# A change to a kernel

A Trainium2 kernel in raw Bass. Each change is traced through the code before it is run; then its result is given, and at the end why.

## The inputs

The reference program's inputs, by name, type and shape:

~~~text
x: float32 [8, 1024, 128]
adj: float32 [8, 1024, 1024]
L0_gnn_W1: float32 [5, 128, 256]
L0_gnn_b1: float32 [5, 256]
L0_gnn_W2: float32 [5, 256, 128]
L0_gnn_b2: float32 [5, 128]
L0_gnn_fusion_w: float32 [5]
L1_gnn_epsilon: float32 []
L1_gnn_W1: float32 [128, 512]
L1_gnn_b1: float32 [512]
L1_gnn_rms_weight: float32 [512]
L1_gnn_W2: float32 [512, 128]
L1_gnn_b2: float32 [128]
L2_gnn_gamma: float32 [128]
L2_gnn_beta: float32 [128]
L2_gnn_W_self: float32 [128, 128]
L2_gnn_W_neigh: float32 [128, 128]
L3_gnn_W: float32 [128, 128]
L3_gnn_b: float32 [128]
~~~

## The kernel

This version passes the check below. Parts that the changes do not touch are left out, as marked.

~~~python
from contextlib import ExitStack
import numpy as np
import concourse.bass as bass
from concourse import mybir
B, N, D, HID = 8, 1024, 128, 512
P = 128
NB = N // P
HB = NB // 2
HALF = N // 2
KH = HID // P
G0, T0, S0 = 5, 2, 32
E0 = 256
N0 = 25
XS = 3
RS = 4
GROUPS = [list(range(25)), [0, 1, 2, 3, 4, 5, 6, 7, 8], [0, 9, 10, 11, 12, 13, 14], [6, 7, 8, 12, 13, 14],
# ... lines 17 to 21 left out
AX = mybir.AxisListType
def cnt(graph, per_graph, c):
    return graph * per_graph + c
def need(eng, sem, value):
    if isinstance(value, int) and value <= 0:
        return
    eng.wait_ge(sem, value)
def build(nc, t_in, out):
    x_d, adjT_d = t_in["x"], t_in["adjT"]
    x0_d = nc.dram_tensor("x_layer0", (T0, P, D), F32).ap()
    with ExitStack() as ctx:
        def sb(name, shape, dt=F32, where=ctx):
            return where.enter_context(nc.sbuf_tensor(name, shape, dt))
        def sem(name):
            return ctx.enter_context(nc.semaphore(name))
        def bank(name):
            return ctx.enter_context(nc.psum_tensor(name, [P, HALF], F32))
        acc12 = [bank("acc12_0"), bank("acc12_1")]
        acc3 = [bank("acc3_0"), bank("acc3_1")]
        hid = [bank("hid_0"), bank("hid_1")]
        turn = bank("turn")
        mlp = bank("mlp")
        p1_bank = [turn, mlp]
        X = sb("X", [P, XS * N])
        raw = sb("raw", [P, RS, N])
        rowsum = sb("rowsum", [P, N])
        v1H, v1L = sb("v1H", [P, N], F32R), sb("v1L", [P, N], F32R)
# ... lines 49 to 51 left out
        xn = sb("xn", [P, HALF])
        fT = sb("fT", [P, HALF])
        t = [sb("t_0", [P, HALF]), sb("t_1", [P, HALF])]
        t1 = [sb("t1_0", [P, HALF]), sb("t1_1", [P, HALF])]
# ... lines 56 to 74 stand in the diff
        def small(name, *shape):
            return {k: [sb(f"{name}_{k}_{g}", [P, *shape]) for g in range(2)] for k in ln}
        mv, negmean, veps = small("mv", HB, 2), small("negmean", HB), small("veps", HB)
        rstd, shift = small("rstd", HB), small("shift", HB)
        tick = sb("tick", [P, 2])
        junk = sb("junk", [P, HID], mybir.dt.bfloat16)
# ... lines 81 to 87 left out
        dsafe = sb("dsafe", [P, 16])
        dpow = sb("dpow", [P, 16])
        sc_b = sb("sc_b", [P, 16])
        sc_p = sb("sc_p", [P, 16])
# ... lines 92 to 113 stand in the diff
            fsum = sb0("fsum", [P, 2])
            cw = sb0("cw", [P, G0])
            st0 = sb0("st0", [P, T0, 6])
            mv0 = sb0("mv0", [P, T0, 2])
            ve0 = sb0("ve0", [P, T0])
            rs0 = sb0("rs0", [P, T0])
            dg0 = sb0("dg0", [P, 4, T0 * G0])
            di0 = sb0("di0", [P, T0 * G0])
            wself = sb0("wself", [P, D])
            epsI = sb0("epsI", [P, P])
            b1r2 = sb0("b1r2", [2, HID])
            b1hi = sb0("b1hi", [2, HID], F32R)
            b1lo = sb0("b1lo", [2, HID])
        adjL = sb("adjL", [P, 2 * NB * N], F32R)
        l0_in, l0_w, w_in, const_ready = sem("l0_in"), sem("l0_w"), sem("w_in"), sem("const_ready")
# ... lines 129 to 137 stand in the diff
        summed = sem("summed")
        sc_kept = sem("scales_kept")
        rs_mm, deg_steps, deg_pow = sem("rs_mm"), sem("deg_steps"), sem("deg_pow")
        ln_steps = {k: sem(k + "_steps") for k in ln}
        pow_done = {k: sem(k + "_pow") for k in ln}
        ln_rstd = {k: sem(k + "_rstd") for k in ln}
        relu_done = {k: sem(k + "_relu") for k in ("ln1", "ln2a", "ln3")}
        vH = {k: sem(f"v{k}_hi") for k in (1, 2, 3)}
        vL = {k: sem(f"v{k}_lo") for k in (1, 2, 3)}
        xb2 = sem("x_plus_b2")
        a1_mm, a2_mm = sem("a1_mm"), sem("a2_mm")
        a3_tile = sem("a3_tile")
        agg_copied, nb_copied, o_copied = sem("agg_copied"), sem("nb_copied"), sem("o_copied")
        agg_copied2, nb_copied2, o_copied2 = sem("agg_copied2"), sem("nb_copied2"), sem("o_copied2")
        w1_mm, turn_mm, w2_mm = sem("w1_mm"), sem("turn_mm"), sem("w2_mm")
        squared, msq, rms, weighted = sem("squared"), sem("mean_square"), sem("rms"), sem("weighted")
        silu_done, sT_copied, x1_done = sem("silu_done"), sem("sT_copied"), sem("x1_done")
        xn_steps, v2_scaled = sem("xn_steps"), sem("v2_scaled")
        xnT_mm, xnT_copied, p1_mm, p1_copied, p2_mm = (sem(s) for s in ("xnT_mm", "xnT_copied", "p1_mm", "p1_copied", "p2_mm"))
        z_done, xz_done, sp_steps, x2_done = sem("z_done"), sem("x_relu_z"), sem("softplus_steps"), sem("x2_done")
        hT_mm, hT_copied, t3_mm, v3_steps = sem("hT_mm"), sem("hT_copied"), sem("t3_mm"), sem("v3_steps")
        oT_mm, o_scaled, x3_done = sem("oT_mm"), sem("o_scaled"), sem("x3_done")
        stored = [sem("stored_0"), sem("stored_1")]
        def xcols(graph, k0, k):
            return X[:, bass.ds((graph % XS) * N + k0 * D, k * D)]
        def tile_cols(graph, j, c0, c):
            return bass.ds(((graph + 1) % 2) * (NB * N) + j * N + c0, c)
        def blk(ap, k):
            return ap[:, k * D:(k + 1) * D]
        def by_block(ap):
            return ap.rearrange("p (k d) -> p k d", d=D)
        def over_blocks(ap, k=HB):
            return ap[:, :].unsqueeze(1).broadcast_to([P, k, D])
        block = ctx.enter_context(nc.Block())
        @block.sync
        def _(sp):
            def load(c):
                for g in range(2):
# ... lines 176 to 191 stand in the diff
            def load_x0(c):
                sp.wait_ge(xm_in, cnt(c, 16, 16))
# ... lines 194 to 201 stand in the diff
                        sp.wait_ge(lo_ready, cnt(c - 1, NB, NB))
                        sp.wait_ge(rs_mm, cnt(c - 1, 1, 1))
                    sp.dma_start(raw[:, j % RS, :],
                                 adjT_d[bass.ds(c, 1), j * P:(j + 1) * P, :].rearrange("a p n -> p (a n)")
                                 ).then_inc(raw_in[j % RS], 16)
            def store(p):
                for g in range(2):
                    sp.wait_ge(x3_done, cnt(p, 2, g + 1))
                    sp.dma_start(out[bass.ds(p, 1), g * HALF:(g + 1) * HALF, :].rearrange("a (k p) d -> p (a k) d", p=P),
                                 by_block(xcols(p, g * HB, HB))).then_inc(stored[g], 16)
# ... lines 212 to 215 left out
            with sp.Fori(2, B - 1) as i:
                load(i + 1)
                store(i - 1)
            for p in range(B - 2, B):
                store(p)
            for g in range(2):
                sp.wait_ge(stored[g], 16 * B)
        @block.tensor
# ... lines 224 to 281 stand in the diff
            def phase_p(b, p):
                if p is not None:
                    for g in range(2):
                        pe.wait_ge(nb_copied if g == 0 else nb_copied2, cnt(p, 1, 1))
                        for k in range(HB):
# ... lines 287 to 305 stand in the diff
                                            False, k == HB - 1)
                        last.then_inc(a1_mm, 1)
            def phase_q(b, p):
                for s in range(NB + 3):
                    if b is not None and s < NB:
# ... lines 311 to 318 left out
                        mm(hid[s % 2][:, :], onesR[:, :], b1R[:, :], start=False, stop=True).then_inc(w1_mm, 1)
# ... lines 320 to 409 left out
            with pe.Fori(1, B) as i:
                phase_p(i, i - 1)
                phase_q(i, i - 1)
                phase_r(i, i - 1)
            phase_p(None, B - 1)
            phase_q(None, B - 1)
            phase_r(None, B - 1)
# ... lines 417 to 442 stand in the diff
                    act.wait_ge(a3_tile, cnt(c - 2, NB, j + 1))
                if j == 0 and (not isinstance(c, int) or c >= 1):
                    act.wait_ge(deg_steps, cnt(c - 1, 4, 3))
# ... lines 446 to 467 stand in the diff
                for k in range(HB):
                    last = a(blk(dst, k), xcols(graph, g * HB + k, 1), ACT.Relu, scale=rstd[kind][g][:, k:k + 1],
                             bias=shift[kind][g][:, k:k + 1])
                last.then_inc(relu_done[kind], 1)
            def v_hi(which, H, graph, g, ready, value):
                act.wait_ge(ready, value)
                a(H[:, g * HALF:(g + 1) * HALF], (t1 if which == 1 else t)[g][:, :], ACT.Copy).then_inc(vH[which], 1)
            def phase_p(b, p):
                if p is not None:
                    act.wait_ge(nb_copied2, cnt(p, 1, 1))
                    for g in range(2):
                        act.wait_ge(p1_mm, cnt(p, 2, g + 1))
                        a(z[g][:, :], p1_bank[g][:, :], ACT.Copy).then_inc(p1_copied, 1)
# ... lines 481 to 486 left out
                    for g in range(2):
                        act.wait_ge(sp_steps, cnt(p, 6, 1 + g))
                        a(z[g][:, :], z[g][:, :], ACT.Exp, scale=-1.0).then_inc(sp_steps, 1)
                    for g in range(2):
                        act.wait_ge(sp_steps, cnt(p, 6, 3 + g))
                        a(z[g][:, :], z[g][:, :], ACT.Ln, bias=1.0).then_inc(sp_steps, 1)
# ... lines 493 to 534 left out
            def phase_r(b, p, c):
# ... lines 536 to 543 left out
                if p is not None:
# ... lines 545 to 547 left out
                    a(colT[:, 0:HALF], acc3[0][:, :], ACT.Copy).then_inc(o_copied, 1)
                if b is not None:
# ... lines 550 to 552 left out
                    a(fT[:, :], hid[0][:, :], ACT.Copy).then_inc(xnT_copied, 1)
                if b is not None:
                    v_hi(2, v2H, b, 1, v2_scaled, cnt(b, 2, 2))
                if c is not None:
# ... lines 557 to 560 left out
                    for g in range(2):
                        v_hi(1, v1H, c, g, relu_done["ln1"], cnt(c, 2, g + 1))
                if b is not None:
                    act.wait_ge(xnT_mm, cnt(b, 2, 2))
                    act.wait_ge(p1_mm, cnt(b, 2, 1))
                    a(fT[:, :], hid[1][:, :], ACT.Copy).then_inc(xnT_copied, 1)
                    act.wait_ge(a2_mm, cnt(b, 2, 1))
                    if p is not None:
# ... lines 569 to 577 stand in the diff
            with act.Fori(1, B - 1) as i:
                phase_p(i, i - 1)
                phase_q(i, i - 1, i + 1)
                phase_r(i, i - 1, i + 1)
            phase_p(B - 1, B - 2)
            phase_q(B - 1, B - 2, None)
            phase_r(B - 1, B - 2, None)
            phase_p(None, B - 1)
            phase_q(None, B - 1, None)
            phase_r(None, B - 1, None)
        @block.vector
        def _(dve):
            v = nc.vector
            def setup():
                v.memset(ones[:, :], 1.0)
# ... lines 593 to 665 stand in the diff
                v.tensor_copy(onesR[:, :], ones[0:2, :].broadcast_to([2, P])).then_inc(const_ready, 1)
                dve.wait_ge(const_ready, 2)
                v.tensor_copy(epsH[:, :], epsI[:, :])
                v.tensor_tensor(b1lo[:, :], b1r2[:, :], b1hi[:, :].bitcast(F32), ALU.subtract).then_inc(const_ready, 1)
                dve.wait_ge(const_ready, 3)
                v.tensor_tensor(epsL[:, :], epsI[:, :], epsH[:, :].bitcast(F32), ALU.subtract)
                v.tensor_scalar(b1lo[:, :], b1lo[:, :], ident[0:2, 1:2], None, ALU.mult).then_inc(const_ready, 1)
                dve.wait_ge(const_ready, 4)
                v.scalar_tensor_tensor(b1R[:, :], b1hi[:, :].bitcast(F32), ident[0:2, 0:1], b1lo[:, :],
                                       ALU.mult, ALU.add).then_inc(const_ready, 1)
            def split_lo(c, j):
                dve.wait_ge(hi_ready, cnt(c, NB, j + 1))
                if j < RS and j % 2:
                    dve.wait_ge(summed, cnt(c, 2 * (NB - 1), 2 * j))
                cols = tile_cols(c, j, 0, N)
                v.tensor_tensor(adjL[:, cols], raw[:, j % RS, :], adjH[:, cols].bitcast(F32), ALU.subtract
                                ).then_inc(lo_ready, 1)
            def stats(kind, graph, g, source):
                steps = ln_steps[kind]
                v.tensor_copy(tick[:, 0:1], power[:, 0:1])
                for k in range(HB):
                    last = v.bn_stats(stat6[:, k, :], source(k))
                last.then_inc(steps, 1)
                dve.wait_ge(steps, cnt(graph, 6, 3 * g + 1))
                v.tensor_copy(tick[:, 1:2], power[:, 0:1])
                for k in range(HB):
                    last = v.bn_aggr(mv[kind][g][:, k, :], stat6[:, k, :])
                last.then_inc(steps, 1)
                dve.wait_ge(steps, cnt(graph, 6, 3 * g + 2))
                v.tensor_scalar(negmean[kind][g][:, :], mv[kind][g][:, :, 0], -1.0, None, ALU.mult)
                v.tensor_scalar(veps[kind][g][:, :], mv[kind][g][:, :, 1], 1e-5, None, ALU.add).then_inc(steps, 1)
            def v_lo(which, H, L, graph, g):
                dve.wait_ge(vH[which], cnt(graph, 2, g + 1))
                cols = slice(g * HALF, (g + 1) * HALF)
                v.tensor_tensor(L[:, cols], (t1 if which == 1 else t)[g][:, :], H[:, cols].bitcast(F32), ALU.subtract).then_inc(vL[which], 1)
            def xsrc(graph, g):
                return lambda k: xcols(graph, g * HB + k, 1)
# ... lines 703 to 814 left out
            def phase_r(b, p, c):
# ... lines 816 to 853 left out
                if b is not None:
# ... lines 855 to 857 left out
                    v.tensor_copy(colT[:, HALF:], acc12[1][:, :]).then_inc(nb_copied2, 1)
            def stats_1(c, g):
                if g == 0:
                    dve.wait_ge(x0_in, cnt(c, 16, 16))
# ... lines 862 to 872 stand in the diff
            with dve.Fori(1, B - 1) as i:
                phase_p(i, i - 1, i + 1)
                phase_q(i, i - 1, i + 1)
                phase_r(i, i - 1, i + 1)
            phase_p(B - 1, B - 2, None)
            phase_q(B - 1, B - 2, None)
            phase_r(B - 1, B - 2, None)
            phase_p(None, B - 1, None)
# ... lines 881 to 883 left out
        def _(pool):
            gp = nc.gpsimd
            def pw(dst, src, n):
                return gp.tensor_tensor(dst, src, power[:, 0:n], ALU.pow)
            def add_rows(c, j):
                for h in range(2):
                    add_half(c, j, h)
            def add_half(c, j, h):
                cols = slice(h * HALF, (h + 1) * HALF)
                if h == 0:
                    pool.wait_ge(raw_in[j % RS], cnt(c, 16 * (NB // RS), 16 * (j // RS + 1)))
                if j == 1:
                    if h == 0:
                        pool.wait_ge(raw_in[0], cnt(c, 16 * (NB // RS), 16))
                        if not isinstance(c, int) or c >= 1:
                            pool.wait_ge(rs_mm, cnt(c - 1, 1, 1))
                    first = raw[:, 0, cols]
                else:
                    pool.wait_ge(summed, cnt(c, 2 * (NB - 1), 2 * (j - 2) + h + 1))
                    first = rowsum[:, cols]
# ... lines 904 to 922 left out
            def phase_q(b, p, c):
                for s in range(NB):
                    if b is not None:
# ... lines 926 to 929 left out
                        gp.tensor_tensor(sse[:, e:e + 1], ss[:, e:e + 1], rms_eps[:, :], ALU.add).then_inc(msq, 1)
                        pool.wait_ge(msq, cnt(b, NB, s + 1))
                        pw(rrms[:, e:e + 1], sse[:, e:e + 1], 1).then_inc(rms, 1)
                    if c is not None and 1 <= s <= 2 * (RS - 1):
                        add_half(c, (s + 1) // 2, (s + 1) % 2)
                if b is not None:
                    rstd_of("ln2a", b, 0)
                    pool.wait_ge(deg_steps, cnt(b, 4, 3))
                    pw(dpow[:, :], dsafe[:, :], 2 * NB).then_inc(deg_pow, 1)
            def phase_r(b, p, c):
# ... lines 940 to 943 left out
                if c is not None:
                    for j in range(RS, NB - 2):
                        add_rows(c, j)
                    plus_b2(c)
            def plus_b2(c):
# ... lines 949 to 964 stand in the diff
            phase_r(0, None, 1)
            with pool.Fori(1, B - 1) as i:
                phase_p(i, i - 1, i + 1)
                phase_q(i, i - 1, i + 1)
                phase_r(i, i - 1, i + 1)
            phase_p(B - 1, B - 2, None)
            phase_q(B - 1, B - 2, None)
            phase_r(B - 1, B - 2, None)
            phase_p(None, B - 1, None)
def kernel(**inputs):
    import concourse.bacc as bacc
    from concourse.bass_utils import run_bass_kernel_spmd as run
    def laid(a):
# ... lines 978 to 1003 stand in the diff
    t_in = {k[3:]: nc.dram_tensor(k, a.shape, F32, kind="ExternalInput").ap() for k, a in arrays.items()}
    out = nc.dram_tensor("out", x.shape, F32, kind="ExternalOutput").ap()
    build(nc, t_in, out)
    return run(nc, [arrays], core_ids=[0]).results[0]["out"]
~~~

## The check

Each version is built for the chip and then run in the instruction-level simulator with its race detector on. The run must end, and the outputs must be finite and agree with the reference within bounds. A version can fail by a data race, a semaphore race, a deadlock, NaN or inf, wrong values, a read of memory that it has not written, or a refusal by the build. The simulator fills memory that was never written with NaN and refuses most reads of bytes that still belong to an earlier tile.

## Change 1, to the kernel above

~~~diff
--- before.py
+++ after.py
@@ -56,19 +56,19 @@
         u = [sb("u_0", [P, HALF]), sb("u_1", [P, HALF])]
         sT = sb("sT", [P, HALF])
         z = u
-        w1 = sb("w1", [P, HID])
-        w2 = sb("w2", [P, HID])
-        wneigh = sb("wneigh", [P, D])
+        weights_in = sb("weights_in", [P, 2 * HID + 2 * D])
+        w1, w2 = weights_in[:, 0:HID], weights_in[:, HID:2 * HID]
+        wneigh, w3 = weights_in[:, 2 * HID:2 * HID + D], weights_in[:, 2 * HID + D:]
         wsum = sb("wsum", [P, D])
-        w3 = sb("w3", [P, D])
         ident = sb("ident", [P, P])
         epsH, epsL = sb("epsH", [P, P], F32R), sb("epsL", [P, P], F32R)
-        wrms = sb("wrms", [P, HID])
-        b2bc, gam, bet, b3bc = sb("b2bc", [P, D]), sb("gam", [P, D]), sb("bet", [P, D]), sb("b3bc", [P, D])
+        rows_in = sb("rows_in", [P, HID + 4 * D + 1])
+        wrms = rows_in[:, 0:HID]
+        b2bc, gam, bet, b3bc = (rows_in[:, HID + k * D:HID + (k + 1) * D] for k in range(4))
+        eps = rows_in[:, HID + 4 * D:]
         b1R = sb("b1R", [2, HID], F32R)
         onesR = sb("onesR", [2, P], F32R)
         ones = sb("ones", [P, 1])
-        eps = sb("eps", [P, 1])
         power = sb("power", [P, 16])
         stat6 = sb("stat6", [P, HB, 6])
         ln = ["ln1", "ln2a", "ln2b", "ln3"]
@@ -92,22 +92,22 @@
         def sb0(name, shape, dt=F32):
             return sb(name, shape, dt, early)
         with ExitStack() as early:
-            xr = sb0("xr", [P, T0, D])
+            in0 = sb0("in0", [P, 2 * T0 * D + G0])
+            xr, adj0 = (in0[:, k * T0 * D:(k + 1) * T0 * D].rearrange("p (t d) -> p t d", d=D) for k in range(2))
+            member = in0[:, 2 * T0 * D:]
             h0 = sb0("h0", [P, T0, D])
-            adj0 = sb0("adj0", [P, T0, P])
-            member = sb0("member", [P, G0])
             ma = sb0("ma", [P, T0, G0, P])
             gt1 = sb0("gt1", [P, T0, G0 * P])
-            mask0 = sb0("mask0", [P, G0, P])
+            w0 = sb0("w0", [P, 2 * G0 * E0])
+            w10 = w0[:, 0:G0 * E0].rearrange("p (g e) -> p g e", e=E0)
+            w20 = w0[:, G0 * E0:].rearrange("p (g c d) -> p g c d", c=2, d=D)
         adjH = sb("adjH", [P, 2 * NB * N], F32R)
         with ExitStack() as early:
-            w10 = sb0("w10", [P, G0, E0])
-            w20 = sb0("w20", [P, G0, 2, D])
-            b10 = sb0("b10", [P, G0 * E0])
-            b20 = sb0("b20", [P, G0 * D])
-            h10 = sb0("h10", [P, 2, E0])
-            gt2 = sb0("gt2", [P, 2, E0])
-            o0 = sb0("o0", [P, 2, D])
+            b0 = sb0("b0", [P, G0 * (E0 + D)])
+            b10, b20 = b0[:, 0:G0 * E0], b0[:, G0 * E0:]
+            h10 = sb0("h10", [P, 2, T0 * E0])
+            gt2 = sb0("gt2", [P, 2, T0 * E0])
+            o0 = sb0("o0", [P, 2, T0 * D])
             fus = sb0("fus", [P, G0])
             fmx = sb0("fmx", [P, 2])
             fex = sb0("fex", [P, G0])
@@ -129,9 +129,12 @@
         s0_dve, s0_pool, s0_act = sem("layer0_dve"), sem("layer0_pool"), sem("layer0_act")
         s0_own = sem("layer0_dve_own")
         s0_pe, x0_stored = sem("layer0_pe"), sem("x0_stored")
+        gt1_copied = sem("gt1_copied")
         c1_mm, g2_mm, out_mm = sem("c1_mm"), sem("g2_mm"), sem("out_mm")
         c1_scaled, c1_relu, g2_copied = sem("c1_scaled"), sem("c1_relu"), sem("g2_copied")
         out_scaled, out_weighted, x0_added = sem("out_scaled"), sem("out_weighted"), sem("x0_added")
+        first_steps, first_pow, first_rstd = sem("first_steps"), sem("first_pow"), sem("first_rstd")
+        first_relu, first_hi, first_lo = sem("first_relu"), sem("first_hi"), sem("first_lo")
         raw_in = [sem(f"raw_in_{s}") for s in range(RS)]
         xm_in, x0_in = sem("x_in"), sem("x_layer0_in")
         hi_ready, lo_ready = sem("hi_ready"), sem("lo_ready")
@@ -176,16 +179,24 @@
                     need(sp, stored[g], cnt(c - XS, 16, 16) if not isinstance(c, int) or c >= XS else 0)
                 if isinstance(c, int) and c == 0:
                     load_x(c)
-                    load_tiles(c)
-                    sp.wait_ge(x0_added, T0 * G0)
-                    sp.dma_start(x0_d.rearrange("t p d -> p t d"), xr[:]).then_inc(x0_stored, 16)
+                    load_tiles(c, 0, RS)
+                    sp.dma_start(weights_in[:], t_in["weights"]).then_inc(w_in, 16)
+                    sp.dma_start(wself[:], t_in["L2_gnn_W_self"]).then_inc(w_in, 16)
+                    sp.dma_start(rows_in[:, :], t_in["rows"].partition_broadcast(P)).then_inc(w_in, 16)
+                    sp.dma_start(b1r2[:, :], t_in["L1_gnn_b1"].partition_broadcast(2)).then_inc(w_in, 16)
+                    load_tiles(c, RS, NB)
+                    load_x(1)
+                    sp.wait_ge(x0_added, G0)
+                    sp.dma_start(x0_d.rearrange("t p d -> p t d"), xr).then_inc(x0_stored, 16)
                     sp.wait_ge(x0_stored, 16)
+                elif isinstance(c, int) and c == 1:
                     load_x0(c)
+                    load_tiles(c, 0, NB)
                 else:
                     sp.wait_ge(x0_in, cnt(c - 1, 16, 16))
                     load_x(c)
                     load_x0(c)
-                    load_tiles(c)
+                    load_tiles(c, 0, NB)
             def load_x(c):
                 sp.dma_start(by_block(xcols(c, 0, NB)),
                              x_d[bass.ds(c, 1)].rearrange("a (k p) d -> p (a k) d", p=P)).then_inc(xm_in, 16)
@@ -194,8 +205,8 @@
                 sp.dma_start(xcols(c, 0, 1)[0:N0, :],
                              x0_d.rearrange("t (b n) d -> (t b) n d", n=S0)[bass.ds(c, 1), 0:N0, :]
                              .rearrange("a n d -> (a n) d")).then_inc(x0_in, 16)
-            def load_tiles(c):
-                for j in range(NB):
+            def load_tiles(c, j0, j1):
+                for j in range(j0, j1):
                     if j >= RS:
                         sp.wait_ge(lo_ready, cnt(c, NB, (j - RS) // 2 * 2 + 2))
                     elif j == 0 and (not isinstance(c, int) or c):
@@ -224,58 +235,58 @@
         def _(pe):
             mm = nc.tensor.matmul
             def layer0():
-                pe.wait_ge(const_ready, 1)
-                pe.wait_ge(s0_dve, 2)
+                pe.wait_ge(s0_dve, 1)
                 for tt in range(T0):
-                    for g in range(G0):
-                        last = mm(acc12[0][:, tt * G0 + g:tt * G0 + g + 1], ma[:, tt, g, :], ones[:, :],
-                                  start=True, stop=True)
+                    last = mm(acc12[0][:, tt * G0:(tt + 1) * G0], adj0[:, tt, :], member, start=True, stop=True)
                 last.then_inc(s0_pe, 1)
-                pe.wait_ge(s0_dve, 9)
                 pe.wait_ge(s0_act, 2)
                 for tt in range(T0):
+                    pe.wait_ge(s0_dve, 8 + tt)
                     m = ma[:, tt, :, :].rearrange("p g n -> p (g n)")
                     mm(acc3[tt][:, :], h0[:, tt, :], m[:, 0:HALF], start=True, stop=True)
-                    last = mm(hid[tt][:, 0:P], h0[:, tt, :], m[:, HALF:], start=True, stop=True)
-                last.then_inc(s0_pe, 1)
-                pe.wait_ge(l0_w, 16 * 4)
-                pe.wait_ge(s0_act, 4)
-                Q0 = T0 * G0
-                for q in range(Q0 + 2):
-                    if q < Q0:
-                        tt, g = q // G0, q % G0
-                        need(pe, c1_scaled, q - 1)
-                        mm(hid[q % 2][:, 0:E0], gt1[:, tt, g * P:(g + 1) * P], w10[:, g, :],
-                           start=True, stop=True).then_inc(c1_mm, 1)
-                    if 1 <= q <= Q0:
-                        r = q - 1
-                        tt, g = r // G0, r % G0
+                    mm(hid[tt][:, 0:P], h0[:, tt, :], m[:, HALF:], start=True, stop=True).then_inc(s0_pe, 1)
+                pe.wait_ge(l0_w, 16 * 2)
+                pe.wait_ge(gt1_copied, T0)
+                for s in range(G0 + 2):
+                    if s < G0:
+                        need(pe, c1_scaled, s - 1)
+                        for tt in range(T0):
+                            last = mm(hid[s % 2][:, tt * E0:(tt + 1) * E0], gt1[:, tt, s * P:(s + 1) * P],
+                                      w10[:, s, :], start=True, stop=True)
+                        last.then_inc(c1_mm, 1)
+                    if 1 <= s <= G0:
+                        r = s - 1
                         pe.wait_ge(c1_relu, r + 1)
                         need(pe, g2_copied, r)
-                        for c in range(2):
-                            last = mm(turn[:, c * P:(c + 1) * P], h10[:, r % 2, c * P:(c + 1) * P],
-                                      ma[:, tt, g, :], start=True, stop=True)
+                        for k in range(2 * T0):
+                            last = mm(blk(turn, k), h10[:, r % 2, k * P:(k + 1) * P], ma[:, k // 2, r, :],
+                                      start=True, stop=True)
                         last.then_inc(g2_mm, 1)
-                    if q >= 2:
-                        r = q - 2
-                        g = r % G0
+                    if s >= 2:
+                        r = s - 2
                         pe.wait_ge(g2_copied, r + 1)
                         need(pe, out_scaled, r)
-                        for c in range(2):
-                            last = mm(mlp[:, 0:D], gt2[:, r % 2, c * P:(c + 1) * P], w20[:, g, c, :],
+                        for k in range(2 * T0):
+                            tt, c = k // 2, k % 2
+                            last = mm(blk(mlp, tt), gt2[:, r % 2, k * P:(k + 1) * P], w20[:, r, c, :],
                                       start=(c == 0), stop=(c == 1))
                         last.then_inc(out_mm, 1)
+                    if s >= G0:
+                        j = s - G0 + 1
+                        pe.wait_ge(lo_ready, j + 1)
+                        a_tile(0, acc12, 1, v1H, v1L, j, False)
             def split_mm(dst, sH, sL, mH, mL, start, stop):
                 mm(dst, sH, mH, start=start, stop=False)
                 mm(dst, sH, mL, start=False, stop=False)
                 return mm(dst, sL, mH, start=False, stop=stop)
             def a_tile(graph, acc, which, H, L, j, last_stop):
-                if j % HB == 0:
+                first = 1 if which == 1 and isinstance(graph, int) and graph == 0 else 0
+                if j % HB == 0 or j == first:
                     pe.wait_ge(vH[which], cnt(graph, 2, j // HB + 1))
                     pe.wait_ge(vL[which], cnt(graph, 2, j // HB + 1))
                 for g in range(2):
                     last = split_mm(acc[g][:, :], blk(H, j), blk(L, j), adjH[:, tile_cols(graph, j, g * HALF, HALF)],
-                                    adjL[:, tile_cols(graph, j, g * HALF, HALF)], j == 0, last_stop and j == NB - 1)
+                                    adjL[:, tile_cols(graph, j, g * HALF, HALF)], j == first, last_stop and j == NB - 1)
                     if last_stop and j == NB - 1 and which == 2:
                         last.then_inc(a2_mm, 1)
                 return last
@@ -287,19 +298,23 @@
                             last = mm(blk(hid[g], k), blk(colT, g * HB + k), wneigh[:, :], start=True, stop=True)
                         last.then_inc(p2_mm, 1)
                 if b is not None:
-                    for j in range(NB):
+                    order = [*range(3, NB), 0] if p is None else list(range(NB))
+                    for j in order:
                         pe.wait_ge(lo_ready, cnt(b, NB, j + 1))
-                        if j < NB - 1:
+                        if j != order[-1]:
                             a_tile(b, acc12, 1, v1H, v1L, j, False)
-                        if j == NB - 3:
+                        if j == order[-3]:
                             pe.wait_ge(summed, cnt(b, 2 * (NB - 1), 2 * (NB - 1)))
                             for k in range(NB):
                                 last = mm(acc3[0][:, k:k + 1], blk(rowsum, k), ones[:, :], start=True, stop=True)
                             last.then_inc(rs_mm, 1)
+                    if p is None:
+                        pe.wait_ge(first_lo, 1)
+                        pe.wait_ge(const_ready, 5)
+                    n = order[-1]
                     for g in range(2):
-                        cols = tile_cols(b, NB - 1, g * HALF, HALF)
-                        split_mm(acc12[g][:, :], blk(v1H, NB - 1), blk(v1L, NB - 1), adjH[:, cols], adjL[:, cols],
-                                 False, False)
+                        cols = tile_cols(b, n, g * HALF, HALF)
+                        split_mm(acc12[g][:, :], blk(v1H, n), blk(v1L, n), adjH[:, cols], adjL[:, cols], False, False)
                         for k in range(HB):
                             n = g * HB + k
                             last = split_mm(blk(acc12[g], k), blk(v1H, n), blk(v1L, n), epsH[:, :], epsL[:, :],
@@ -417,26 +432,11 @@
         @block.scalar
         def _(act):
             a = nc.scalar.activation
-            for dst, name in ((xr, "x0"), (mask0, "mask0"), (member, "member0")):
-                act.dma_start(dst[:], t_in[name]).then_inc(l0_in, 16)
-            act.wait_ge(s0_pool, 1)
-            for tt in range(T0):
-                for q in range(4):
-                    act.dma_start(adj0[q * S0:(q + 1) * S0, tt, q * S0:(q + 1) * S0],
-                                  adjT_d[4 * tt + q, 0:S0, 0:S0]).then_inc(l0_in, 16)
+            act.dma_start(in0[:], t_in["in0"]).then_inc(l0_in, 16)
+            act.dma_start(ident[:, :], t_in["ident"]).then_inc(l0_in, 16)
             act.dma_start(fus[:, :], t_in["L0_gnn_fusion_w"].partition_broadcast(P)).then_inc(l0_in, 16)
-            act.dma_start(ident[:, :], t_in["ident"]).then_inc(l0_in, 16)
-            for dst, name in ((w10, "w10"), (w20, "w20")):
-                act.dma_start(dst[:], t_in[name]).then_inc(l0_w, 16)
-            act.dma_start(b10[:, :], t_in["L0_gnn_b1"].partition_broadcast(P)).then_inc(l0_w, 16)
-            act.dma_start(b20[:, :], t_in["L0_gnn_b2"].partition_broadcast(P)).then_inc(l0_w, 16)
-            for dst, name in ((w1, "L1_gnn_W1"), (w2, "w2"), (wneigh, "L2_gnn_W_neigh"), (wself, "L2_gnn_W_self"),
-                              (w3, "w3T")):
-                act.dma_start(dst[:], t_in[name]).then_inc(w_in, 16)
-            for dst, name in ((wrms, "L1_gnn_rms_weight"), (b2bc, "L1_gnn_b2"), (gam, "L2_gnn_gamma"),
-                              (bet, "L2_gnn_beta"), (b3bc, "L3_gnn_b"), (eps, "L1_gnn_epsilon")):
-                act.dma_start(dst[:], t_in[name].partition_broadcast(P)).then_inc(w_in, 16)
-            act.dma_start(b1r2[:, :], t_in["L1_gnn_b1"].partition_broadcast(2)).then_inc(w_in, 16)
+            act.dma_start(w0[:], t_in["w0"]).then_inc(l0_w, 16)
+            act.dma_start(b0[:, :], t_in["b0"].partition_broadcast(P)).then_inc(l0_w, 16)
             def split_hi(c, j):
                 act.wait_ge(raw_in[j % RS], cnt(c, 16 * (NB // RS), 16 * (j // RS + 1)))
                 if j < NB - 2 and (not isinstance(c, int) or c >= 2):
@@ -446,22 +446,41 @@
                 a(adjH[:, tile_cols(c, j, 0, N)], raw[:, j % RS, :], ACT.Copy,
                   accum_out=deg[:, NB + j:NB + j + 1]).then_inc(hi_ready, 1)
             def layer0():
-                act.wait_ge(s0_dve, 5)
+                split_hi(0, 0)
+                act.wait_ge(s0_dve, 4)
                 a(fex[:, :], fus[:, :], ACT.Exp, bias=fmx[:, 1:2], accum_out=fsum[:, 0:1]).then_inc(s0_act, 1)
-                act.wait_ge(s0_dve, 8)
+                split_hi(0, 1)
+                act.wait_ge(s0_dve, 7)
                 a(h0[:].rearrange("p t d -> p (t d)"), h0[:].rearrange("p t d -> p (t d)"), ACT.Relu).then_inc(s0_act, 1)
+                split_hi(0, 2)
+                split_hi(0, 3)
                 act.wait_ge(s0_pe, 2)
-                for tt in range(T0):
-                    a(gt1[:, tt, 0:HALF], acc3[tt][:, :], ACT.Copy)
-                    a(gt1[:, tt, HALF:], hid[tt][:, 0:P], ACT.Copy).then_inc(s0_act, 1)
-                for q in range(T0 * G0):
-                    act.wait_ge(c1_scaled, q + 1)
-                    a(h10[:, q % 2, :], h10[:, q % 2, :], ACT.Relu).then_inc(c1_relu, 1)
-                    act.wait_ge(g2_mm, q + 1)
-                    need(act, out_mm, q - 1)
-                    a(gt2[:, q % 2, :], turn[:, 0:E0], ACT.Copy).then_inc(g2_copied, 1)
-                    if q < NB:
-                        split_hi(0, q)
+                a(gt1[:, 0, 0:HALF], acc3[0][:, :], ACT.Copy)
+                a(gt1[:, 0, HALF:], hid[0][:, 0:P], ACT.Copy).then_inc(gt1_copied, 1)
+                for s in range(G0 + 2):
+                    if s < G0:
+                        act.wait_ge(c1_scaled, s + 1)
+                        a(h10[:, s % 2, :], h10[:, s % 2, :], ACT.Relu).then_inc(c1_relu, 1)
+                    if 1 <= s <= G0:
+                        r = s - 1
+                        act.wait_ge(g2_mm, r + 1)
+                        need(act, out_mm, r - 1)
+                        a(gt2[:, r % 2, :], turn[:, :], ACT.Copy).then_inc(g2_copied, 1)
+                    if s >= 2:
+                        r = s - 2
+                        act.wait_ge(out_scaled, r + 1)
+                        a(o0[:, 1, :], o0[:, 0, :], ACT.Relu, scale=cw[:, r:r + 1]).then_inc(out_weighted, 1)
+                    if s < 2:
+                        relu("ln1", 0, s)
+                        v_hi(1, v1H, 0, s, relu_done["ln1"], s + 1)
+                    if 2 <= s < 2 + NB - RS:
+                        split_hi(0, RS + s - 2)
+            def first_block():
+                act.wait_ge(first_rstd, 1)
+                a(blk(t1[0], 0), xcols(0, 0, 1), ACT.Relu, scale=rstd["ln1"][0][:, 0:1],
+                  bias=shift["ln1"][0][:, 0:1]).then_inc(first_relu, 1)
+                act.wait_ge(first_relu, 1)
+                a(v1H[:, 0:D], blk(t1[0], 0), ACT.Copy).then_inc(first_hi, 1)
             def relu(kind, graph, g):
                 act.wait_ge(ln_rstd[kind], cnt(graph, 2, g + 1))
                 dst = t1[g] if kind == "ln1" else t[g]
@@ -569,9 +588,7 @@
                         act.wait_ge(oT_mm, cnt(p, 2, 2))
                     a(colT[:, 0:HALF], acc12[0][:, :], ACT.Copy).then_inc(nb_copied, 1)
             layer0()
-            for g in range(2):
-                relu("ln1", 0, g)
-                v_hi(1, v1H, 0, g, relu_done["ln1"], cnt(0, 2, g + 1))
+            first_block()
             phase_p(0, None)
             phase_q(0, None, 1)
             phase_r(0, None, 1)
@@ -593,73 +610,96 @@
                 v.memset(rms_eps[:, :], 1e-6)
                 v.memset(power[:, :], -0.5).then_inc(const_ready, 1)
             def layer0():
-                dve.wait_ge(l0_in, 16 * 13)
+                dve.wait_ge(l0_in, 16 * 3)
                 i2 = ident[:, :].unsqueeze(1).broadcast_to([P, T0, P])
-                v.tensor_tensor(adj0[:], adj0[:], i2, ALU.add).then_inc(s0_dve, 1)
-                dve.wait_ge(s0_dve, 1)
-                for tt in range(T0):
-                    last = v.tensor_tensor(ma[:, tt, :, :], mask0[:], adj0[:, tt, :].unsqueeze(1)
-                                           .broadcast_to([P, G0, P]), ALU.mult)
-                last.then_inc(s0_dve, 1)
-                v.tensor_reduce(fmx[:, 0:1], fus[:, :], AX.X, ALU.max).then_inc(s0_dve, 1)
+                v.tensor_tensor(adj0, adj0, i2, ALU.add).then_inc(s0_dve, 1)
                 for tt in range(T0):
                     last = v.bn_stats(st0[:, tt, :], xr[:, tt, :])
                 last.then_inc(s0_dve, 1)
-                dve.wait_ge(s0_dve, 4)
+                v.tensor_reduce(fmx[:, 0:1], fus[:, :], AX.X, ALU.max).then_inc(s0_dve, 1)
+                dve.wait_ge(s0_dve, 3)
                 for tt in range(T0):
                     v.bn_aggr(mv0[:, tt, :], st0[:, tt, :])
                 v.tensor_scalar(fmx[:, 1:2], fmx[:, 0:1], -1.0, None, ALU.mult).then_inc(s0_dve, 1)
-                dve.wait_ge(s0_dve, 5)
+                dve.wait_ge(s0_dve, 4)
                 v.tensor_scalar(ve0[:, :], mv0[:, :, 1], 1e-5, None, ALU.add).then_inc(s0_dve, 1)
                 dve.wait_ge(s0_pe, 1)
-                v.tensor_scalar(dg0[:, 0, :], acc12[0][:, 0:T0 * G0], 0.0, None, ALU.is_equal)
-                v.tensor_scalar(dg0[:, 1, :], acc12[0][:, 0:T0 * G0], 0.0, None, ALU.not_equal).then_inc(s0_own, 1)
+                v.tensor_tensor(dg0[:, 0, :].rearrange("p (t g) -> p t g", g=G0),
+                                acc12[0][:, 0:T0 * G0].rearrange("p (t g) -> p t g", g=G0),
+                                member.unsqueeze(1).broadcast_to([P, T0, G0]), ALU.mult).then_inc(s0_own, 1)
                 dve.wait_ge(s0_own, 1)
-                v.tensor_tensor(dg0[:, 2, :], acc12[0][:, 0:T0 * G0], dg0[:, 0, :], ALU.add).then_inc(s0_dve, 1)
-                dve.wait_ge(s0_pool, 2)
+                v.tensor_scalar(dg0[:, 1, :], dg0[:, 0, :], 0.0, None, ALU.not_equal)
+                v.tensor_scalar(dg0[:, 2, :], dg0[:, 0, :], 0.0, None, ALU.is_equal).then_inc(s0_own, 1)
+                dve.wait_ge(s0_own, 2)
+                v.tensor_tensor(dg0[:, 2, :], dg0[:, 2, :], dg0[:, 0, :], ALU.add).then_inc(s0_dve, 1)
+                dve.wait_ge(s0_pool, 1)
                 for tt in range(T0):
                     last = v.tensor_scalar(h0[:, tt, :], xr[:, tt, :], mv0[:, tt, 0:1], rs0[:, tt:tt + 1],
                                            ALU.subtract, ALU.mult)
                 last.then_inc(s0_dve, 1)
-                dve.wait_ge(s0_pool, 3)
+                dve.wait_ge(s0_pool, 2)
                 v.tensor_tensor(di0[:, :], dg0[:, 3, :], dg0[:, 1, :], ALU.mult).then_inc(s0_own, 1)
-                dve.wait_ge(s0_own, 2)
-                for q in range(T0 * G0):
-                    m = ma[:, q // G0, q % G0, :]
-                    last = v.tensor_scalar(m, m, di0[:, q:q + 1], None, ALU.mult)
-                last.then_inc(s0_dve, 1)
+                dve.wait_ge(s0_own, 3)
+                for tt in range(T0):
+                    v.tensor_tensor(ma[:, tt, :, :], adj0[:, tt, :].unsqueeze(1).broadcast_to([P, G0, P]),
+                                    di0[:, tt * G0:(tt + 1) * G0].unsqueeze(2).broadcast_to([P, G0, P]), ALU.mult
+                                    ).then_inc(s0_dve, 1)
                 dve.wait_ge(s0_act, 1)
                 v.reciprocal(fsum[:, 1:2], fsum[:, 0:1]).then_inc(s0_own, 1)
-                dve.wait_ge(s0_own, 3)
-                v.scalar_tensor_tensor(cw[:, :], fex[:, :], fsum[:, 1:2], member[:, :], ALU.mult, ALU.mult
+                dve.wait_ge(s0_own, 4)
+                v.scalar_tensor_tensor(cw[:, :], fex[:, :], fsum[:, 1:2], member, ALU.mult, ALU.mult
                                        ).then_inc(s0_dve, 1)
-                dve.wait_ge(s0_dve, 10)
-                dve.wait_ge(l0_w, 16 * 4)
-                Q0 = T0 * G0
-                for q in range(Q0 + 2):
-                    if q < Q0:
-                        g = q % G0
-                        dve.wait_ge(c1_mm, q + 1)
-                        need(dve, g2_mm, q - 1)
-                        v.scalar_tensor_tensor(h10[:, q % 2, :], hid[q % 2][:, 0:E0], di0[:, q:q + 1],
-                                               b10[:, g * E0:(g + 1) * E0], ALU.mult, ALU.add
-                                               ).then_inc(c1_scaled, 1)
-                    if q >= 2:
-                        r = q - 2
-                        tt, g = r // G0, r % G0
+                dve.wait_ge(xm_in, 16)
+                for g in range(2):
+                    stats("ln1", 0, g, xsrc(0, g))
+                split_lo(0, 0)
+                dve.wait_ge(s0_pe, 3)
+                v.tensor_copy(gt1[:, 1, 0:HALF], acc3[1][:, :])
+                v.tensor_copy(gt1[:, 1, HALF:], hid[1][:, 0:P]).then_inc(gt1_copied, 1)
+                dve.wait_ge(l0_w, 16 * 2)
+                for s in range(G0 + 2):
+                    if s < G0:
+                        dve.wait_ge(c1_mm, s + 1)
+                        need(dve, g2_mm, s - 1)
+                        for tt in range(T0):
+                            q = tt * G0 + s
+                            cols = slice(tt * E0, (tt + 1) * E0)
+                            last = v.scalar_tensor_tensor(h10[:, s % 2, cols], hid[s % 2][:, cols], di0[:, q:q + 1],
+                                                          b10[:, s * E0:(s + 1) * E0], ALU.mult, ALU.add)
+                        last.then_inc(c1_scaled, 1)
+                    if s >= 2:
+                        r = s - 2
                         dve.wait_ge(out_mm, r + 1)
-                        v.scalar_tensor_tensor(o0[:, 0, :], mlp[:, 0:D], di0[:, r:r + 1],
-                                               b20[:, g * D:(g + 1) * D], ALU.mult, ALU.add).then_inc(out_scaled, 1)
-                        dve.wait_ge(out_scaled, r + 1)
-                        v.tensor_scalar(o0[:, 1, :], o0[:, 0, :], 0.0, cw[:, g:g + 1], ALU.max, ALU.mult
-                                        ).then_inc(out_weighted, 1)
+                        need(dve, out_weighted, r)
+                        for tt in range(T0):
+                            q = tt * G0 + r
+                            last = v.scalar_tensor_tensor(o0[:, 0, tt * D:(tt + 1) * D], blk(mlp, tt), di0[:, q:q + 1],
+                                                          b20[:, r * D:(r + 1) * D], ALU.mult, ALU.add)
+                        last.then_inc(out_scaled, 1)
+                    if s < RS - 1:
+                        split_lo(0, s + 1)
+                    if s in (3, 4):
+                        v_lo(1, v1H, v1L, 0, s - 3)
+                    if s >= 2:
                         dve.wait_ge(out_weighted, r + 1)
-                        v.tensor_tensor(xr[:, tt, :], xr[:, tt, :], o0[:, 1, :], ALU.add).then_inc(x0_added, 1)
+                        v.tensor_tensor(in0[:, 0:T0 * D], in0[:, 0:T0 * D], o0[:, 1, :], ALU.add).then_inc(x0_added, 1)
                         dve.wait_ge(x0_added, r + 1)
-                    if 1 <= q <= NB:
-                        split_lo(0, q - 1)
+            def first_block():
+                v.tensor_copy(xcols(0, 0, 1)[0:N0, :], xr[0:N0, 0, :]).then_inc(x0_in, 16)
+                dve.wait_ge(x0_in, 16)
+                v.bn_stats(stat6[:, 0, :], xcols(0, 0, 1)).then_inc(first_steps, 1)
+                dve.wait_ge(first_steps, 1)
+                v.bn_aggr(mv["ln1"][0][:, 0, :], stat6[:, 0, :]).then_inc(first_steps, 1)
+                dve.wait_ge(first_steps, 2)
+                v.tensor_scalar(negmean["ln1"][0][:, 0:1], mv["ln1"][0][:, 0, 0:1], -1.0, None, ALU.mult)
+                v.tensor_scalar(veps["ln1"][0][:, 0:1], mv["ln1"][0][:, 0, 1:2], 1e-5, None, ALU.add
+                                ).then_inc(first_steps, 1)
+                for j in range(RS, NB):
+                    split_lo(0, j)
+                dve.wait_ge(first_hi, 1)
+                v.tensor_tensor(v1L[:, 0:D], blk(t1[0], 0), v1H[:, 0:D].bitcast(F32), ALU.subtract).then_inc(first_lo, 1)
             def weights():
-                dve.wait_ge(w_in, 16 * 12)
+                dve.wait_ge(w_in, 16 * 4)
                 v.tensor_tensor(wsum[:, :], wself[:, :], wneigh[:, :], ALU.add)
                 v.tensor_scalar(epsI[:, :], ident[:, :], eps[:, 0:1], None, ALU.mult)
                 v.tensor_copy(b1hi[:, :], b1r2[:, :])
@@ -862,11 +902,8 @@
                 stats("ln1", c, g, xsrc(c, g))
             setup()
             layer0()
+            first_block()
             weights()
-            for g in range(2):
-                stats_1(0, g)
-            for g in range(2):
-                v_lo(1, v1H, v1L, 0, g)
             phase_p(0, None, 1)
             phase_q(0, None, 1)
             phase_r(0, None, 1)
@@ -949,16 +986,25 @@
                 pool.wait_ge(relu_done["ln1"], cnt(c, 2, 2))
                 gp.tensor_tensor(by_block(xcols(c, 0, NB)), by_block(xcols(c, 0, NB)), over_blocks(b2bc, NB), ALU.add
                                  ).then_inc(xb2, 1)
-            gp.memset(adj0[:], 0.0).then_inc(s0_pool, 1)
             pool.wait_ge(const_ready, 1)
+            pool.wait_ge(s0_dve, 5)
+            pw(rs0[:, :], ve0[:, :], T0).then_inc(s0_pool, 1)
             pool.wait_ge(s0_dve, 6)
-            pw(rs0[:, :], ve0[:, :], T0).then_inc(s0_pool, 1)
-            pool.wait_ge(s0_dve, 7)
             pw(dg0[:, 3, :], dg0[:, 2, :], T0 * G0).then_inc(s0_pool, 1)
-            for j in range(1, NB):
-                add_rows(0, j)
+            add_rows(0, 1)
             rstd_of("ln1", 0, 0)
             rstd_of("ln1", 0, 1)
+            for j in range(2, RS):
+                add_rows(0, j)
+            pool.wait_ge(first_steps, 3)
+            pw(rstd["ln1"][0][:, 0:1], veps["ln1"][0][:, 0:1], 1).then_inc(first_pow, 1)
+            pool.wait_ge(first_pow, 1)
+            gp.tensor_tensor(shift["ln1"][0][:, 0:1], negmean["ln1"][0][:, 0:1], rstd["ln1"][0][:, 0:1], ALU.mult
+                             ).then_inc(first_rstd, 1)
+            for j in range(RS, NB):
+                add_rows(0, j)
+            pool.wait_ge(first_relu, 1)
+            pool.wait_ge(w_in, 16 * 4)
             plus_b2(0)
             phase_p(0, None, 1)
             phase_q(0, None, 1)
@@ -978,26 +1024,28 @@
         return np.ascontiguousarray(a)
     x, adj = np.asarray(inputs["x"]), np.asarray(inputs["adj"])
     node = np.arange(P) % S0
-    graph = np.arange(P) // S0
-    member = np.stack([np.isin(node, g) for g in GROUPS], 1)
-    mask = member[:, None, :] & member[None, :, :] & (graph[:, None] == graph[None, :])[:, :, None]
+    member = np.stack([np.isin(node, g) for g in GROUPS], 1).astype(np.float32)
+    corners = np.zeros((P, T0, P), np.float32)
+    for g in range(B):
+        t, q = divmod(g, P // S0)
+        corners[q * S0:(q + 1) * S0, t, q * S0:(q + 1) * S0] = adj[g, 0:S0, 0:S0].T
+    w20 = np.asarray(inputs["L0_gnn_W2"]).reshape(G0, 2, P, D).transpose(2, 0, 1, 3).reshape(P, G0 * 2 * D)
+    w10 = np.asarray(inputs["L0_gnn_W1"]).transpose(1, 0, 2).reshape(P, G0 * E0)
+    w2 = np.asarray(inputs["L1_gnn_W2"]).reshape(KH, P, D).transpose(1, 0, 2).reshape(P, KH * D)
     arrays = {
         "x": x,
         "adjT": adj.transpose(0, 2, 1),
-        "x0": x[:, 0:S0].reshape(T0, P, D).transpose(1, 0, 2),
-        "mask0": mask.transpose(0, 2, 1).astype(np.float32),
-        "member0": member.astype(np.float32),
+        "in0": np.concatenate([x[:, 0:S0].reshape(T0, P, D).transpose(1, 0, 2).reshape(P, T0 * D),
+                               corners.reshape(P, T0 * P), member], 1),
         "ident": np.eye(P, dtype=np.float32),
-        "w10": np.asarray(inputs["L0_gnn_W1"]).transpose(1, 0, 2),
-        "w20": np.asarray(inputs["L0_gnn_W2"]).reshape(G0, 2, P, D).transpose(2, 0, 1, 3),
-        "L0_gnn_b1": np.asarray(inputs["L0_gnn_b1"]).reshape(-1),
-        "L0_gnn_b2": np.asarray(inputs["L0_gnn_b2"]).reshape(-1),
-        "w2": np.asarray(inputs["L1_gnn_W2"]).reshape(KH, P, D).transpose(1, 0, 2).reshape(P, KH * D),
-        "w3T": np.asarray(inputs["L3_gnn_W"]).T,
-        "L1_gnn_epsilon": np.asarray(inputs["L1_gnn_epsilon"]).reshape(1),
+        "w0": np.concatenate([w10, w20], 1),
+        "b0": np.concatenate([np.asarray(inputs[f"L0_gnn_b{k}"]).reshape(-1) for k in (1, 2)]),
+        "weights": np.concatenate([np.asarray(inputs["L1_gnn_W1"]), w2, np.asarray(inputs["L2_gnn_W_neigh"]),
+                                   np.asarray(inputs["L3_gnn_W"]).T], 1),
+        "rows": np.concatenate([np.asarray(inputs[name]).reshape(-1) for name in (
+            "L1_gnn_rms_weight", "L1_gnn_b2", "L2_gnn_gamma", "L2_gnn_beta", "L3_gnn_b", "L1_gnn_epsilon")]),
     }
-    for name in ("L0_gnn_fusion_w", "L1_gnn_W1", "L1_gnn_b1", "L1_gnn_rms_weight", "L1_gnn_b2", "L2_gnn_gamma",
-                 "L2_gnn_beta", "L2_gnn_W_self", "L2_gnn_W_neigh", "L3_gnn_b"):
+    for name in ("L0_gnn_fusion_w", "L1_gnn_b1", "L2_gnn_W_self"):
         arrays[name] = np.asarray(inputs[name])
     nc = bacc.Bacc("TRN2", target_bir_lowering=False, num_devices=1, dynamic_dma_scratch_size=1024)
     arrays = {f"in_{k}": laid(a) for k, a in arrays.items()}
~~~

### Trace

1. Diff in order.
 - Weights become views of `weights_in` and `rows_in`. The layer-0 inputs become `in0`, `w0` and `b0`, and `h10`, `gt2`, `o0` double.
 - New semaphores are `gt1_copied` and `first_*`.
 - SP loads the weights, then `load_x(1)`, then stores x0. A new `c == 1` branch follows.
 - PE layer 0 runs five steps over both tiles, then `a_tile` for j=1,2. `phase_p` for graph 0 takes order 3..7,0.
 - ACT loads fewer tensors and interleaves `split_hi`, `relu`, `v_hi`.
 - DVE drops the mask, interleaves `stats`, `split_lo`, `v_lo`, and adds `first_block`, which increments `x0_in` by 16.
 - Pool recomputes block 0's rstd. The host packs arrays.

2. Space and overlays. Does any early tensor reach slot 1, which graph 0 uses (`(graph + 1) % 2`, from 32768 bytes)? First group: 2068 + 1024 + 5120 + 5120 + 10240 = 23572. Second group: 7680 + 4096 + 4096 + 2048 + 1024 + 6144 = 25088, plus under 1 KiB of small tiles. Both stay in slot 0. Graph 1 writes slot 0 only after its raw tiles arrive, and `load_tiles(1, ...)` waits `lo_ready` 8, which DVE raises in `first_block` after its read of `xr`.

3. DMA counts. `l0_in`: `in0`, `ident`, `fus` = 48, and DVE waits `16 * 3`. `l0_w`: `w0`, `b0` = 32, waited by PE and DVE. `w_in`: four loads on SP = 64, waited by `weights()` and Pool. Host concatenations: 256 + 256 + 5 = 517 columns; `rows` 512 + 512 + 1. The views agree.

4. `s0_dve` sequence: adj0 1, bn_stats 2, max 3, aggr and negation 4, ve0 5, dg0 6, h0 7, ma 8 and 9, cw 10. ACT waits 4 for `fmx` and 7 for `h0`. Pool waits 5 and 6. PE waits 1, then `8 + tt`. `s0_own` runs 1,2,3,4 and each wait matches. `s0_pe` gives 1, 2, 3; ACT takes tile 0 at 2 and DVE tile 1 at 3.

5. Is the missing mask wrong arithmetic? `dg0[0]` is the degree times `member`, so `di0` is zero on non-members through `dg0[1]`. `ma` rows are scaled by `di0`, so a non-member row contributes nothing in both products. Its own output is multiplied by `cw`, which holds `member`. ACT's `Relu` with `scale=cw` equals the old form because `cw` is not negative.

6. PSUM in the five-step loop. `hid[s % 2]` takes two 256-column groups, exactly one bank. `turn` takes four start/stop blocks. `mlp` closes tile 0 before opening tile 1, so clearing bits harms nothing. Reuse: `hid` waits `c1_scaled` s-1, `turn` waits `g2_copied` r, `mlp` waits `out_scaled` r. First use of `hid` waits `gt1_copied` 2. SBUF reuse: `gt2` waits `out_mm` r-1 and `h10` waits `g2_mm` s-1. For `o0[:, 1, :]`, ACT's next write waits `out_scaled` r+1, which DVE issues after its wait on `x0_added` r.

7. Deadlock by hand. ACT s=2 wants raw tile 4; SP wants `lo_ready` 2, given by `split_lo(0, 1)` in DVE s=0 after `summed` 2 from Pool's `add_rows(0, 1)`. ACT s=4 wants tile 6; SP wants `lo_ready` 4, from `split_lo(0, 3)` in DVE s=2. That needs `summed` 6 from Pool's j=3, reached after `rstd_of`, whose stats precede the DVE loop. DVE s=2 wants `out_weighted` 1, which ACT issues before `split_hi(0, 4)`. PE s=5 wants `vL` 1, given in DVE s=3. No cycle appears.

8. Graph 0's accumulation. `a_tile` j=1 at s=5 has `j == first`, so it starts the bank; j=2 at s=6, then 3 to 7, then tile 0 with `False`. j=1 waits `vH` and `vL` 1; j=4 waits 2. Tile 0 waits `first_lo`. `rs_mm` comes at `order[-3]`, j=6, before tile 0. Every tile enters once.

9. Rewrites of block 0. Could `first_block` overwrite `negmean` while Pool still reads it? ACT's `relu("ln1", 0, 0)` at s=0 waits Pool's rstd, ACT later raises `out_weighted`, and DVE waits it before `first_block`. The same chain covers X block 0. For `t1[0]`, `v_lo` is earlier on DVE than `first_steps`, which leads to Pool's `first_rstd` and ACT's rewrite. `plus_b2(0)` waits `first_relu`.

10. `xm_in` is shared by two loads. Can `load_x(1)` fill DVE's `xm_in` 16? It is issued after `load_tiles(c, RS, NB)`, whose first wait is `lo_ready` 2, and DVE produces that after passing `dve.wait_ge(xm_in, 16)`. This closes.

11. `x0_in` now has two kinds of writer. DVE: `v.tensor_copy(xcols(0, 0, 1)[0:N0, :], ...).then_inc(x0_in, 16)`, then `dve.wait_ge(x0_in, 16)`, then `bn_stats` of that block. SP: `load_x0(1)` also increments `x0_in` by 16. Which comes first?
 - SP's chain is `x0_added` 5, the store of `xr`, `x0_stored` 16, then branch `c == 1`: `load_x0(1)`, whose printed wait is `xm_in` 32.
 - DVE raises `x0_added` 5 with the last addition, before the copy is issued. So nothing in that chain comes after the copy.
 - The `c == 1` branch lost `sp.wait_ge(x0_in, cnt(c - 1, 16, 16))`, which the general branch keeps and which formerly covered c=1. With it, graph c's increments could start only after graph c-1's were complete.
 
12. Consequence of step 11. The value 16 can be made by the copy's increment, or by the DMA's sixteen single increments. The Trainium skill's DMA page says each engine posts its own +1 (or the sequencer posts the remainder at once), and that two transfers in flight on one semaphore can satisfy a wait meant for one of them. The wait would then pass without the copy finished, and `bn_stats` would read X block 0 unordered with the copy. The VectorE page says consecutive DVE operations do not by themselves make a read-after-write safe. In simulated time the copy almost surely wins, since SP has a full store to finish first, so values stay right. The missing order is structural all the same: no printed line puts `load_x0(1)` after the copy or after DVE's wait. The other `load` lines needing `stored` ask nothing for c=1, since c < `XS`. The lines around the calls of `load` are left out.

13. Is an increment of 16 on a compute instruction legal? The skill's overview lists compute semaphores as stepping by 1, but prints no refusal for another amount. This stays a smaller risk of a build refusal.

14. Weighing. Space, counts, arithmetic, PSUM reuse and progress all close. The open fault is `x0_in`: DVE's wait for 16 can be met by two unordered sources, because the branch for graph 1 has no wait on the earlier value. The forecast is that the race detector reports this semaphore; the remaining chance is that it accepts the wait because the copy's increment is earlier on the waiting engine.

Verdict before the run: it fails with a semaphore race (chance of passing: 33 in 100).

### Result

The version failed with a semaphore race.

~~~text
SemaphoreRace: SP (I-74) increments semaphore 131:x_layer0_in from 16 to 32 and is not ordered after DVE (I-2454)'s wait for it >= 16, which can be met by DVE (I-2452) (incremented it to 16) and also by this update: on hardware the wait may pass after either.
~~~

## Trying a fix

Steps 11 and 12 found this. SP's I-74, raising `x_layer0_in` from 16 to 32, is `load_x0(1)`; DVE's I-2452 is the copy in `first_block`, and I-2454 waits for 16. The `c == 1` branch needs back its SP wait for 16, ahead of that load.

~~~diff
--- before.py
+++ after.py
@@ -191,4 +191,5 @@
                     sp.wait_ge(x0_stored, 16)
                 elif isinstance(c, int) and c == 1:
+                    sp.wait_ge(x0_in, cnt(c - 1, 16, 16))
                     load_x0(c)
                     load_tiles(c, 0, NB)
~~~

SP's increments for graph 1 now follow the copy's increment, the only one that DVE's wait for 16 can count, so they are safe even if they are not ordered after the wait itself. The copy needs only `x0_added` 5 on DVE and nothing that SP issues later, so no cycle arises. No space or count changes. The remaining risk is a second fault in this large rewrite of layer 0 that the first message hid. Chance of passing: 77 in 100.

The patched version gave wrong values.

~~~text
output 0 (8, 1024, 128): relative error 1.093e-01 (under 2e-2 is asked for); farthest at (2, 947, 9): 0.2186497449874878 for 3.9592528343200684
~~~

### A second try, on top of the first

The first fault is gone: the run reached the comparison, and a fault of change 1 that it hid now shows. PE's `phase_p` sets `n = order[-1]` once, before `for g in range(2)`, but the inner loop assigns `n = g * HB + k`. After g=0, `n` is 3, so for g=1 `tile_cols(b, n, ...)` and `blk(v1H, n)` take tile 3. Columns 512 to 1023 count tile 3 twice and omit tile 7, or tile 0 for graph 0. The farthest element, node 947, lies in that half. The old lines named `NB - 1` directly. Step 8's "Every tile enters once" missed this. The repair has to keep the closing tile through both halves, so a name of its own suffices and leaves the identity term's index alone.

~~~diff
--- before.py
+++ after.py
@@ -313,8 +313,9 @@
                         pe.wait_ge(first_lo, 1)
                         pe.wait_ge(const_ready, 5)
-                    n = order[-1]
+                    tail = order[-1]
                     for g in range(2):
-                        cols = tile_cols(b, n, g * HALF, HALF)
-                        split_mm(acc12[g][:, :], blk(v1H, n), blk(v1L, n), adjH[:, cols], adjL[:, cols], False, False)
+                        cols = tile_cols(b, tail, g * HALF, HALF)
+                        split_mm(acc12[g][:, :], blk(v1H, tail), blk(v1L, tail), adjH[:, cols], adjL[:, cols],
+                                 False, False)
                         for k in range(HB):
                             n = g * HB + k
~~~

Both halves now add tile 7, or tile 0 for graph 0, exactly once, while the inner loop keeps its own `n`. No wait, count or allocation changes, and the closing tile's `lo_ready` wait already stands before these products. The last run ended with no race reported, so ordering should hold. What remains is a second numeric fault in the rewritten layer 0, whose printed arithmetic agrees with the old form on recounting. Chance of passing: 92 in 100.

The patched version passed the check.

The pass confirms both hunks together; the run before it showed the race gone with the first alone. The patched version was not run on a chip. The patch cures both faults. It gives up only the chance for `load_x0(1)` to overlap DVE's copy: the graph 1 tile loads behind it already wait for `lo_ready` 8, which DVE raises after that copy. The rest of change 1 is kept.

## Why change 1 failed

The deciding rule for the race is this: an increment that a wait for at least a count did not count, but that could help to meet it in place of a counted one, must be ordered after that wait, or after the increments that the wait counted. In the old kernel graph 1 took the general branch, whose `sp.wait_ge(x0_in, cnt(c - 1, 16, 16))` kept each load behind the earlier value, and graph 0's value came from one load alone.

The wrong values follow a rule of Python: a nested loop that assigns a name leaves its last value there for the outer loop's next pass. The old closing product named `NB - 1`, which no loop could overwrite.

The DMA page warns that transfers sharing a semaphore can fill each other's wait, so the hazard is real in principle. Whether a chip would read block 0 too early was not tried: a full store and its receipt stand before SP's load, but neither is ordered after the copy.

The trace in hindsight. Step 11 and step 12's argument about the race decided the first result, and they hold. The result settles step 13's doubt: the build accepted an increment of 16 on a compute instruction. Step 12 noted the left-out call lines, and its timing estimate was a guess.

Step 8 is false at "Every tile enters once", and step 14's claim that "arithmetic" closes falls with it. Step 12's "so values stay right" can stand only for what the race does to the values. As a forecast for the whole version it does not hold: with the race gone, the run gave wrong values at a relative error of 1.093e-01.

To carry over. When a second engine starts to increment a semaphore that another engine waits on, check that each later increment is ordered after every wait it could satisfy without being counted by it, or after the increments which that wait counts, especially where a special-cased iteration drops the general branch's wait. When a constant in a loop becomes a variable, check that no inner loop assigns the same name before a later pass reads it.
